# Moving the factorization-machine square sums from Pool and Vector to Scalar, and splitting the last layer-2 tile into two column halves

A Trainium2 kernel in raw Bass, reviewed for correctness before it was run.

## The reference

~~~python
import numpy as np
import jax
import jax.numpy as jnp
def _softmax(x, axis=-1):
    return jax.nn.softmax(x, axis=axis)
def _gelu(x):
    return jax.nn.gelu(x, approximate=True)
def _silu(x):
    return jax.nn.silu(x)
def _sigmoid(x):
    return jax.nn.sigmoid(x)
def _layernorm(x, axis=-1, eps=1e-05):
    m = jnp.mean(x, axis=axis, keepdims=True)
    v = jnp.var(x, axis=axis, keepdims=True)
    return (x - m) / jnp.sqrt(v + eps)
def _scatter_add(tgt, idx, src, axis=0):
    return tgt.at[idx].add(src)
def _segment_sum(src, seg, n):
    return jax.ops.segment_sum(src, seg, n)
kernel_name = 'mk_rec_standalone_d1_rec_r8_88d6e7'
def setup_inputs(seed: int=0):
    np.random.seed(seed)
    _w = jnp.asarray
    def _rec_inputs():
        import jax
        import jax.numpy as jnp
        _rk = jax.random.key(seed)
        r_visual = 0.000121155 + 1.00018 * jax.random.normal(jax.random.fold_in(_rk, 1), (2048, 256), jnp.float32)
        r_user_id = jax.random.randint(jax.random.fold_in(_rk, 2), (2048,), 79, 999919, jnp.int32)
        r_hour = jax.random.randint(jax.random.fold_in(_rk, 3), (2048,), 0, 24, jnp.int32)
        r_scale = jax.random.uniform(jax.random.fold_in(_rk, 4), (2048, 1), jnp.float32, 0.0, 0.999884)
        r_gender = jax.random.randint(jax.random.fold_in(_rk, 5), (2048,), 0, 2, jnp.int32)
        r_age = jax.random.randint(jax.random.fold_in(_rk, 6), (2048,), 0, 8, jnp.int32)
        r_attribute = jax.random.randint(jax.random.fold_in(_rk, 7), (2048,), 0, 40, jnp.int32)
        return (r_visual, r_user_id, r_hour, r_scale, r_gender, r_age, r_attribute)
    r_visual, r_user_id, r_hour, r_scale, r_gender, r_age, r_attribute = _rec_inputs()
    def _L0_rec_setup():
        import jax, jax.numpy as jnp
        import numpy as np
        NUM_USERS = 125000
        NUM_AGES = 8
        NUM_ATTR = 40
        FACE_K = 64
        VISUAL_DIM = 256
        HIDDEN = 512
        BATCH = 2048
        VOCAB = NUM_USERS + 24 + 2 + NUM_AGES + NUM_ATTR
        key = jax.random.key(seed)
        ks = jax.random.split(key, 24)
        s = 0.02
        inp = {'user_id': jax.random.randint(ks[0], (BATCH,), 0, NUM_USERS), 'hour': jax.random.randint(ks[1], (BATCH,), 0, 24), 'visual': jax.random.normal(ks[2], (BATCH, VISUAL_DIM), jnp.float32), 'scale': jax.random.uniform(ks[3], (BATCH, 1), jnp.float32), 'gender': jax.random.randint(ks[4], (BATCH,), 0, 2), 'age': jax.random.randint(ks[5], (BATCH,), 0, NUM_AGES), 'attribute': jax.random.randint(ks[6], (BATCH,), 0, NUM_ATTR), 'user_emb': jax.random.normal(ks[7], (NUM_USERS, FACE_K), jnp.float32) * s, 'hour_emb': jax.random.normal(ks[8], (24, FACE_K), jnp.float32) * s, 'gender_emb': jax.random.normal(ks[9], (2, FACE_K), jnp.float32) * s, 'age_emb': jax.random.normal(ks[10], (NUM_AGES, FACE_K), jnp.float32) * s, 'attr_emb': jax.random.normal(ks[11], (NUM_ATTR, FACE_K), jnp.float32) * s, 'visu_w': jax.random.normal(ks[12], (FACE_K, VISUAL_DIM), jnp.float32) * s, 'visu_b': jnp.zeros((FACE_K,), jnp.float32), 'fm_w': jax.random.normal(ks[13], (2, VOCAB), jnp.float32) * s, 'fm_b': jnp.zeros((2,), jnp.float32), 'w1': jax.random.normal(ks[14], (HIDDEN, 6 * FACE_K), jnp.float32) * s, 'b1': jnp.zeros((HIDDEN,), jnp.float32), 'w2': jax.random.normal(ks[15], (HIDDEN, HIDDEN), jnp.float32) * s, 'b2': jnp.zeros((HIDDEN,), jnp.float32), 'w3': jax.random.normal(ks[16], (2, HIDDEN), jnp.float32) * s, 'b3': jnp.zeros((2,), jnp.float32)}
        return inp
    _L0_rec_all = _L0_rec_setup()
    _L0_rec_in = {k: v for k, v in _L0_rec_all.items() if k in ('user_emb', 'hour_emb', 'gender_emb', 'age_emb', 'attr_emb', 'visu_w', 'visu_b', 'fm_w', 'fm_b', 'w1', 'b1', 'w2', 'b2', 'w3', 'b3')}
    del _L0_rec_all
    return {'r_visual': r_visual, 'r_user_id': r_user_id, 'r_hour': r_hour, 'r_scale': r_scale, 'r_gender': r_gender, 'r_age': r_age, 'r_attribute': r_attribute, 'L0_rec_user_emb': _L0_rec_in['user_emb'], 'L0_rec_hour_emb': _L0_rec_in['hour_emb'], 'L0_rec_gender_emb': _L0_rec_in['gender_emb'], 'L0_rec_age_emb': _L0_rec_in['age_emb'], 'L0_rec_attr_emb': _L0_rec_in['attr_emb'], 'L0_rec_visu_w': _L0_rec_in['visu_w'], 'L0_rec_visu_b': _L0_rec_in['visu_b'], 'L0_rec_fm_w': _L0_rec_in['fm_w'], 'L0_rec_fm_b': _L0_rec_in['fm_b'], 'L0_rec_w1': _L0_rec_in['w1'], 'L0_rec_b1': _L0_rec_in['b1'], 'L0_rec_w2': _L0_rec_in['w2'], 'L0_rec_b2': _L0_rec_in['b2'], 'L0_rec_w3': _L0_rec_in['w3'], 'L0_rec_b3': _L0_rec_in['b3']}
def reference(r_visual, r_user_id, r_hour, r_scale, r_gender, r_age, r_attribute, L0_rec_user_emb, L0_rec_hour_emb, L0_rec_gender_emb, L0_rec_age_emb, L0_rec_attr_emb, L0_rec_visu_w, L0_rec_visu_b, L0_rec_fm_w, L0_rec_fm_b, L0_rec_w1, L0_rec_b1, L0_rec_w2, L0_rec_b2, L0_rec_w3, L0_rec_b3):
    import jax
    import jax.numpy as jnp
    def _L0_rec_ref(user_id, hour, visual, scale, gender, age, attribute, user_emb, hour_emb, gender_emb, age_emb, attr_emb, visu_w, visu_b, fm_w, fm_b, w1, b1, w2, b2, w3, b3):
        import jax, jax.numpy as jnp
        import numpy as np
        NUM_USERS = 125000
        NUM_AGES = 8
        NUM_ATTR = 40
        FACE_K = 64
        VISUAL_DIM = 256
        HIDDEN = 512
        BATCH = 2048
        VOCAB = NUM_USERS + 24 + 2 + NUM_AGES + NUM_ATTR
        B = user_id.shape[0]
        cols = jnp.stack([user_id, NUM_USERS + hour, NUM_USERS + 24 + gender, NUM_USERS + 24 + 2 + age, NUM_USERS + 24 + 2 + NUM_AGES + attribute], axis=1)
        linear_part = fm_w[:, cols].sum(axis=2).T + fm_b
        user = user_emb[user_id]
        hr = hour_emb[hour]
        face = jnp.stack([gender_emb[gender], attr_emb[attribute], age_emb[age]], axis=1)
        face = scale[:, None, :] * jnp.tanh(face)
        embeddings = jnp.concatenate([user[:, None, :], hr[:, None, :], face], axis=1)
        so = jnp.square(embeddings.sum(axis=1)) - jnp.square(embeddings).sum(axis=1)
        second_order = 0.5 * so.sum(axis=1)
        fm = linear_part + second_order[:, None]
        vis = visual @ visu_w.T + visu_b
        x = jnp.concatenate([embeddings.reshape(B, 5 * FACE_K), vis], axis=1)
        x = jax.nn.relu(x @ w1.T + b1)
        x = jax.nn.relu(x @ w2.T + b2)
        x = x @ w3.T + b3
        return jax.nn.softmax(fm + x, axis=1)
    y = _L0_rec_ref(r_user_id, r_hour, r_visual, r_scale, r_gender, r_age, r_attribute, L0_rec_user_emb, L0_rec_hour_emb, L0_rec_gender_emb, L0_rec_age_emb, L0_rec_attr_emb, L0_rec_visu_w, L0_rec_visu_b, L0_rec_fm_w, L0_rec_fm_b, L0_rec_w1, L0_rec_b1, L0_rec_w2, L0_rec_b2, L0_rec_w3, L0_rec_b3)
    return y
_drawn_inputs = setup_inputs
def setup_inputs(seed=0):
    import zlib
    import numpy as np
    out = dict(_drawn_inputs(seed))
    spreads = {'L0_rec_visu_b': (0.0, 0.8),
     'L0_rec_fm_b': (0.0, 0.662),
     'L0_rec_b1': (0.0, 0.8),
     'L0_rec_b2': (0.0, 2.0),
     'L0_rec_b3': (0.0, 0.697)}
    factors = {'r_visual': 8.0,
     'r_scale': 8.0,
     'L0_rec_user_emb': 24.539,
     'L0_rec_hour_emb': 25.325,
     'L0_rec_gender_emb': 8.0,
     'L0_rec_age_emb': 8.0,
     'L0_rec_attr_emb': 8.0,
     'L0_rec_visu_w': 8.0,
     'L0_rec_w1': 8.0,
     'L0_rec_w2': 8.0,
     'L0_rec_fm_w': 8.0}
    for name, (base, spread) in spreads.items():
        noise = np.random.default_rng([zlib.crc32(name.encode()), seed]).standard_normal(out[name].shape)
        drawn = base * np.exp(spread * noise) if base else spread * noise
        out[name] = jnp.asarray(drawn.astype(out[name].dtype))
    for name, factor in factors.items():
        out[name] = (out[name] * factor).astype(out[name].dtype)
    return out
~~~

## The kernel before

This version passed the check below.

~~~python
import concourse.bass as bass
from concourse import mybir
from contextlib import ExitStack
P = 128
ROWS = 2048
GROUP = 256
TILES_PER_GROUP = GROUP // P
GROUPS = ROWS // GROUP
TILES = ROWS // P
EMB = 64
VIS = 256
HIDDEN = 512
KT = HIDDEN // P
FIELD_SIZES = (24, 2, 8, 40)
LOOKUP = sum(FIELD_SIZES)
BIAS_ROWS = 2
ROWS_A = LOOKUP + BIAS_ROWS
ROWS_B = LOOKUP - FIELD_SIZES[0]
ROWS_X = ROWS_A + ROWS_B
USERS = 125000
VOCAB = USERS + LOOKUP
WARM_UP = (10, 5, 3)
FM_COLS = 2 * EMB + 4
FOLD_COLS = 2 * ROWS_X
CONST_COLS = 3
VISW_COLS = 2 * EMB
SMALL_EARLY = FOLD_COLS + CONST_COLS
SMALL_LATE = VISW_COLS + 1 + P
def rec_program(nc, visual, user_ids, lookup_inputs, scale_cols, user_emb, fm_user, hidden1_w, fold_w,
                small_early, small_late, b1_row, lookup_tables, w2, out_rows, out):
    fp32 = mybir.dt.float32
    fp32r = mybir.dt.float32r
    i32 = mybir.dt.int32
    ALU = mybir.AluOpType
    ACT = mybir.ActivationFunctionType
    AX = mybir.AxisListType.X
    ctx = ExitStack()
    with ctx:
        def sb(name, shape, dt=fp32):
            return ctx.enter_context(nc.sbuf_tensor(name, shape, dt))
        def pb(name, shape, dt=fp32):
            return ctx.enter_context(nc.psum_tensor(name, shape, dt))
        def sem(name):
            return ctx.enter_context(nc.semaphore(name))
        def r(ap):
            return ap.bitcast(fp32r)
        ids = sb("ids", [P, TILES], i32)
        lookup_in = sb("lookup_in", [ROWS_X, 2, ROWS], i32)
        codes = lookup_in[:, 0, :]
        scale_b = lookup_in[:, 1, :].bitcast(fp32)
        scale_c = sb("scale_c", [P, TILES])
        vis_in = sb("vis_in", [P, 2, ROWS])
        early = sb("early", [P, SMALL_EARLY])
        late = sb("late", [P, SMALL_LATE])
        fold_t = early[:, 0:FOLD_COLS].rearrange("p (n r) -> p n r", n=2)
        consts = early[:, FOLD_COLS:SMALL_EARLY]
        visw = late[:, 0:VISW_COLS].rearrange("p (k d) -> p k d", k=2)
        visb = late[:, VISW_COLS:VISW_COLS + 1]
        ident = late[:, VISW_COLS + 1:SMALL_LATE]
        b1_sb = sb("b1_sb", [1, HIDDEN + ROWS_X])
        w1_raw = sb("w1_raw", [P, HIDDEN])
        fold_w_sb = sb("fold_w_sb", [P, 2, HIDDEN])
        tab = sb("tab", [ROWS_A, FM_COLS])
        w2_raw = sb("w2_raw", [P, KT, HIDDEN])
        out_b = sb("out_b", [P, 3, HIDDEN])
        b2_b = out_b[:, 0, :]
        w3_b = out_b[:, 1:3, :]
        warm = sb("warm", [P, HIDDEN], mybir.dt.bfloat16)
        w1_hi = sb("w1_hi", [P, HIDDEN])
        w1_lo = sb("w1_lo", [P, HIDDEN])
        w2_hi = sb("w2_hi", [P, KT, HIDDEN])
        w2_lo = sb("w2_lo", [P, KT, HIDDEN])
        fold_hi = sb("fold_hi", [ROWS_X, HIDDEN])
        fold_lo = sb("fold_lo", [ROWS_X, HIDDEN])
        norm_sink = sb("norm_sink", [ROWS_A, 2, EMB])
        tab_hi = sb("tab_hi", [ROWS_A, FM_COLS])
        tab_lo = sb("tab_lo", [ROWS_A, FM_COLS])
        id_neg = sb("id_neg", [P, 2, TILES])
        id_wrap = sb("id_wrap", [P, 2, TILES])
        emb_idx = sb("emb_idx", [P, TILES], i32)
        fm_idx = sb("fm_idx", [P, TILES], i32)
        user_rows = sb("user_rows", [P, TILES, EMB])
        fm_rows = sb("fm_rows", [P, TILES, 2])
        user_pad = sb("user_pad", [P, 2, TILES_PER_GROUP, P])
        sc_hi = sb("sc_hi", [ROWS_X, 2, GROUP])
        sc_raw = sb("sc_raw", [ROWS_X, 2, GROUP])
        sc_part = sb("sc_part", [ROWS_X, 2, GROUP])
        hot_scaled = sb("hot_scaled", [ROWS_X, 2, GROUP])
        hot = sb("hot", [ROWS_A, 2, GROUP])
        xa_hi = sb("xa_hi", [P, 2, GROUP])
        xa_lo = sb("xa_lo", [P, 2, GROUP])
        h_hi = sb("h_hi", [P, 2, KT, GROUP])
        h_lo = sb("h_lo", [P, 2, KT, GROUP])
        face_scaled = sb("face_scaled", [P, 2, TILES_PER_GROUP, EMB])
        fm_sum = sb("fm_sum", [P, TILES, EMB])
        fm_small = sb("fm_small", [P, TILES, 4])
        fm_total = sb("fm_total", [P, TILES, EMB])
        fm_sq = sb("fm_sq", [P, TILES, EMB])
        user_sq = sb("user_sq", [P, TILES, EMB])
        sum_sq = sb("sum_sq", [P, TILES])
        user_norm = sb("user_norm", [P, TILES])
        scale2 = sb("scale2", [P, TILES])
        norms = sb("norms", [P, 4, TILES])
        base_lin = sb("base_lin", [P, TILES, 2])
        base = sb("base", [P, TILES, 2])
        hidden2 = sb("hidden2", [P, 4, HIDDEN])
        dot_sink = sb("dot_sink", [P, 4, 2, HIDDEN])
        mlp = sb("mlp", [P, TILES, 2])
        logits = sb("logits", [P, TILES, 2])
        top = sb("top", [P, TILES])
        shifted = sb("shifted", [P, TILES, 2])
        expd = sb("expd", [P, TILES, 2])
        denom = sb("denom", [P, TILES])
        inv = sb("inv", [P, TILES])
        probs = sb("probs", [P, TILES, 2])
        ps_xa = pb("ps_xa", [P, 512])
        ps_h = [pb(f"ps_h{j}", [P, 2, GROUP]) for j in range(2)]
        ps_fm = pb("ps_fm", [P, 512])
        ps_l2 = [pb(f"ps_l2_{j}", [P, HIDDEN]) for j in range(4)]
        ids_in = sem("ids_in")
        first_in = sem("first_in")
        second_in = sem("second_in")
        rest_in = sem("rest_in")
        vis_first_in = sem("vis_first_in")
        vis_second_in = sem("vis_second_in")
        vis_rest_in = sem("vis_rest_in")
        early_in = sem("early_in")
        late_in = sem("late_in")
        w1_in = sem("w1_in")
        fold_in = sem("fold_in")
        tab_in = sem("tab_in")
        w2_in = [sem(f"w2_in{k}") for k in range(2)]
        out_rows_in = sem("out_rows_in")
        b1_in = sem("b1_in")
        scale_c_in = sem("scale_c_in")
        user_in = [sem(f"user_in{p}") for p in range(2)]
        fm_rows_in = sem("fm_rows_in")
        out_done = sem("out_done")
        dve_step = sem("dve_step")
        act_step = sem("act_step")
        pool_step = sem("pool_step")
        pad_zeroed = sem("pad_zeroed")
        emb_idx_ready = sem("emb_idx_ready")
        fm_idx_ready = sem("fm_idx_ready")
        tables_tanh = sem("tables_tanh")
        fold_done = sem("fold_done")
        fold_hi_done = sem("fold_hi_done")
        fold_lo_done = sem("fold_lo_done")
        w1_hi_done = sem("w1_hi_done")
        w1_lo_done = sem("w1_lo_done")
        w2_hi_done = sem("w2_hi_done")
        w2_lo_done = sem("w2_lo_done")
        tab_hi_done = sem("tab_hi_done")
        tab_lo_done = sem("tab_lo_done")
        warm_zeroed = sem("warm_zeroed")
        dots_done = sem("dots_done")
        pad_ready = sem("pad_ready")
        scale_parts = sem("scale_parts")
        scale_merged = sem("scale_merged")
        hots_ready = sem("hots_ready")
        xa_ready = sem("xa_ready")
        xa_hi_done = sem("xa_hi_done")
        xa_lo_done = sem("xa_lo_done")
        h_ready = sem("h_ready")
        h_hi_done = sem("h_hi_done")
        h_lo_done = sem("h_lo_done")
        fm_ready = sem("fm_ready")
        fm_face_done = sem("fm_face_done")
        fm_taken = sem("fm_taken")
        l2_ready = sem("l2_ready")
        l2_free = sem("l2_free")
        user_norm_done = sem("user_norm_done")
        sum_sq_done = sem("sum_sq_done")
        logits_shifted = sem("logits_shifted")
        exp_done = sem("exp_done")
        probs_done = sem("probs_done")
        LOOP_STEPS = GROUPS - 2
        def cols(g):
            return bass.ds(g * GROUP, GROUP)
        def tiles(g):
            return bass.ds(g * TILES_PER_GROUP, TILES_PER_GROUP)
        block = ctx.enter_context(nc.Block())
        @block.sync
        def _(sp):
            def rows(lo, hi, arrived, vis_arrived):
                sp.dma_start(lookup_in[:, :, lo:hi], lookup_inputs[:, :, lo:hi]).then_inc(arrived, 16)
                sp.dma_start(vis_in[:, :, lo:hi], visual[:, :, lo:hi]).then_inc(vis_arrived, 16)
            sp.dma_start(ids[:], user_ids).then_inc(ids_in, 16)
            sp.dma_start(early[:], small_early).then_inc(early_in, 16)
            sp.dma_start(fold_w_sb[:], fold_w).then_inc(fold_in, 16)
            sp.dma_start(b1_sb[:], b1_row).then_inc(b1_in, 16)
            sp.dma_start(late[:], small_late).then_inc(late_in, 16)
            rows(0, GROUP, first_in, vis_first_in)
            sp.dma_start(w1_raw[:], hidden1_w).then_inc(w1_in, 16)
            rows(GROUP, 2 * GROUP, second_in, vis_second_in)
            for k in range(2):
                sp.dma_start(w2_raw[:, 2 * k:2 * k + 2, :], w2[:, 2 * k:2 * k + 2, :]).then_inc(w2_in[k], 16)
            sp.dma_start(tab[:, 0:2 * EMB + 2], lookup_tables).then_inc(tab_in, 16)
            sp.dma_start(scale_c[:], scale_cols).then_inc(scale_c_in, 16)
            sp.dma_start(out_b[:], out_rows.rearrange("(a j) n -> a j n", a=1)
                         .to_broadcast([P, 3, HIDDEN])).then_inc(out_rows_in, 16)
            for pair in range(1, GROUPS // 2):
                if pair > 1:
                    sp.wait_ge(rest_in, 16 * (pair - 1))
                    sp.wait_ge(vis_rest_in, 16 * (pair - 1))
                rows(pair * 2 * GROUP, (pair + 1) * 2 * GROUP, rest_in, vis_rest_in)
            sp.wait_ge(probs_done, 1)
            sp.dma_start(out, probs[:]).then_inc(out_done, 16)
            sp.wait_ge(out_done, 16)
        @block.gpsimd
        def _(pool):
            nc.gpsimd.memset(user_pad[:], 0.0).then_inc(pad_zeroed, 1)
            pool.wait_ge(emb_idx_ready, 1)
            for t in range(TILES):
                g = t // TILES_PER_GROUP
                if t % TILES_PER_GROUP == 0 and g >= 2:
                    pool.wait_ge(user_in[g % 2], 16 * TILES_PER_GROUP * (g // 2))
                nc.gpsimd.indirect_dma_start(
                    out=user_rows[:, t, :], out_offset=None, in_=user_emb,
                    in_offset=bass.IndirectOffsetOnAxis(ap=emb_idx[:, t:t + 1], axis=0),
                ).then_inc(user_in[g % 2], 16)
            pool.wait_ge(fm_idx_ready, 1)
            for t in range(TILES):
                nc.gpsimd.indirect_dma_start(
                    out=fm_rows[:, t, :], out_offset=None, in_=fm_user,
                    in_offset=bass.IndirectOffsetOnAxis(ap=fm_idx[:, t:t + 1], axis=0),
                ).then_inc(fm_rows_in, 16)
            for p in range(2):
                pool.wait_ge(user_in[p], 16 * TILES // 2)
            nc.gpsimd.tensor_tensor(out=user_sq[:], in0=user_rows[:], in1=user_rows[:],
                                    op=ALU.mult).then_inc(user_norm_done, 1)
            done = 0
            for n, groups in enumerate((GROUPS - 2, GROUPS)):
                part = slice(done * TILES_PER_GROUP, groups * TILES_PER_GROUP)
                done = groups
                pool.wait_ge(fm_taken, groups + 1)
                nc.gpsimd.tensor_tensor(out=fm_total[:, part, :], in0=fm_sum[:, part, :],
                                        in1=user_rows[:, part, :], op=ALU.add).then_inc(pool_step, 1)
                pool.wait_ge(pool_step, n + 1)
                nc.gpsimd.tensor_tensor(out=fm_sq[:, part, :], in0=fm_total[:, part, :],
                                        in1=fm_total[:, part, :], op=ALU.mult).then_inc(sum_sq_done, 1)
        @block.scalar
        def _(act):
            def scale_split(g, parity):
                nc.scalar.activation(r(sc_hi[:, parity, :]), scale_b[:, cols(g)], ACT.Copy)
                nc.scalar.mul(sc_raw[:, parity, :], scale_b[:, cols(g)],
                              consts[0:ROWS_X, 2:3]).then_inc(scale_parts, 1)
            def pad_copy(g, parity):
                act.wait_ge(user_in[parity], pad_level(g, parity))
                nc.scalar.activation(user_pad[:, parity, :, EMB:P], user_rows[:, tiles(g), :],
                                     ACT.Copy).then_inc(pad_ready, 1)
            def pad_level(g, parity):
                return (g - parity) * (16 * TILES_PER_GROUP // 2) + 16 * TILES_PER_GROUP
            act.wait_ge(early_in, 16)
            nc.scalar.activation(fold_t[EMB:P, 0, :], fold_t[EMB:P, 0, :], ACT.Tanh)
            nc.scalar.activation(fold_t[:, 1, :], fold_t[:, 1, :], ACT.Tanh).then_inc(tables_tanh, 1)
            act.wait_ge(first_in, 16)
            scale_split(0, 0)
            act.wait_ge(fold_done, 1)
            nc.scalar.activation(r(fold_hi[:]), ps_l2[0][0:ROWS_X, :], ACT.Copy).then_inc(fold_hi_done, 1)
            act.wait_ge(pad_zeroed, 1)
            pad_copy(0, 0)
            act.wait_ge(w1_in, 16)
            nc.scalar.activation(r(w1_hi[:]), w1_raw[:], ACT.Copy).then_inc(w1_hi_done, 1)
            def w2_split(k):
                nc.scalar.activation(r(w2_hi[:, k, :]), w2_raw[:, k, :], ACT.Copy).then_inc(w2_hi_done, 1)
            act.wait_ge(second_in, 16)
            scale_split(1, 1)
            act.wait_ge(late_in, 16)
            act.wait_ge(xa_ready, 1)
            nc.scalar.activation(r(xa_hi[:, 0, :]), ps_xa[:, 0:GROUP], ACT.Identity,
                                 bias=visb[:, 0:1]).then_inc(xa_hi_done, 1)
            act.wait_ge(w2_in[0], 16)
            w2_split(0)
            w2_split(1)
            act.wait_ge(w2_in[1], 16)
            w2_split(2)
            pad_copy(1, 1)
            w2_split(3)
            def hidden_hi(g, parity):
                for j in range(2):
                    act.wait_ge(h_ready, g * 2 + j + 1)
                    nc.scalar.activation(r(h_hi[:, parity, 2 * j:2 * j + 2, :]), ps_h[j][:],
                                         ACT.Relu).then_inc(h_hi_done, 1)
            hidden_hi(0, 0)
            act.wait_ge(tab_in, 16)
            nc.scalar.activation(tab[:, EMB:2 * EMB], tab[:, EMB:2 * EMB], ACT.Tanh).then_inc(act_step, 1)
            act.wait_ge(act_step, 1)
            nc.scalar.activation(norm_sink[:, 0, :], tab[:, 0:EMB], ACT.Square,
                                 accum_out=tab[:, 2 * EMB + 2:2 * EMB + 3])
            nc.scalar.activation(norm_sink[:, 1, :], tab[:, EMB:2 * EMB], ACT.Square,
                                 accum_out=tab[:, 2 * EMB + 3:2 * EMB + 4]).then_inc(act_step, 1)
            act.wait_ge(act_step, 2)
            nc.scalar.activation(r(tab_hi[:]), tab[:], ACT.Copy).then_inc(tab_hi_done, 1)
            def step(g, parity, codes_ahead):
                nxt = 1 - parity
                act.wait_ge(xa_ready, g + 2)
                nc.scalar.activation(r(xa_hi[:, nxt, :]), ps_xa[:, 0:GROUP], ACT.Identity,
                                     bias=visb[:, 0:1]).then_inc(xa_hi_done, 1)
                if codes_ahead:
                    pad_copy(g + 2, parity)
                    act.wait_ge(rest_in, (g - parity) * 8 + 16)
                    act.wait_ge(scale_merged, g + 1)
                    scale_split(g + 2, parity)
                hidden_hi(g + 1, nxt)
            with act.Fori(0, LOOP_STEPS // 2) as i:
                for parity in range(2):
                    step(i * 2 + parity, parity, True)
            step(GROUPS - 2, 0, False)
            act.wait_ge(logits_shifted, 1)
            nc.scalar.activation(expd[:], shifted[:], ACT.Exp).then_inc(exp_done, 1)
        @block.vector
        def _(dve):
            linked = [0]
            def link(ins):
                linked[0] += 1
                ins.then_inc(dve_step, 1)
                dve.wait_ge(dve_step, linked[0])
            nc.vector.memset(warm[:], 0.0).then_inc(warm_zeroed, 1)
            dve.wait_ge(ids_in, 16)
            for n, (size, idx, ready) in enumerate(((USERS, emb_idx, emb_idx_ready), (VOCAB, fm_idx, fm_idx_ready))):
                link(nc.vector.tensor_scalar(id_neg[:, n, :], ids[:], 0.0, float(size), ALU.is_lt, ALU.mult))
                link(nc.vector.tensor_tensor(id_wrap[:, n, :], id_neg[:, n, :], ids[:], ALU.add))
                nc.vector.tensor_scalar(idx[:], id_wrap[:, n, :], 0.0, float(size - 1), ALU.max,
                                        ALU.min).then_inc(ready, 1)
            nc.vector.memset(inv[:], 0.0).then_inc(l2_free, 4)
            nc.vector.memset(denom[:], 0.0).then_inc(dots_done, 4)
            nc.vector.memset(top[:], 0.0).then_inc(fm_taken, 1)
            def make_hots(g, parity):
                dve.wait_ge(scale_parts, g + 1)
                nc.vector.scalar_tensor_tensor(out=sc_part[:, parity, :], in0=sc_hi[:, parity, :],
                                               scalar=consts[0:ROWS_X, 1:2], in1=sc_raw[:, parity, :],
                                               op0=ALU.mult, op1=ALU.add).then_inc(scale_merged, 1)
                nc.vector.tensor_scalar(r(hot[:, parity, :]), codes[0:ROWS_A, cols(g)],
                                        consts[0:ROWS_A, 0:1], None, ALU.is_equal)
                dve.wait_ge(scale_merged, g + 1)
                nc.vector.scalar_tensor_tensor(out=r(hot_scaled[:, parity, :]), in0=codes[:, cols(g)],
                                               scalar=consts[0:ROWS_X, 0:1], in1=sc_part[:, parity, :],
                                               op0=ALU.is_equal, op1=ALU.mult).then_inc(hots_ready, 1)
            def inputs_lo(g, parity):
                dve.wait_ge(xa_hi_done, g + 1)
                nc.vector.scalar_tensor_tensor(out=r(xa_lo[:, parity, :]), in0=ps_xa[:, 0:GROUP],
                                               scalar=visb[:, 0:1], in1=xa_hi[:, parity, :],
                                               op0=ALU.add, op1=ALU.subtract).then_inc(xa_lo_done, 1)
            def hidden_lo(g, parity):
                for j in range(2):
                    dve.wait_ge(h_hi_done, g * 2 + j + 1)
                    nc.vector.scalar_tensor_tensor(out=r(h_lo[:, parity, 2 * j:2 * j + 2, :]), in0=ps_h[j][:],
                                                   scalar=0.0, in1=h_hi[:, parity, 2 * j:2 * j + 2, :],
                                                   op0=ALU.max, op1=ALU.subtract).then_inc(h_lo_done, 1)
            def fm_take(g, parity):
                dve.wait_ge(fm_ready, g + 1)
                ps = ps_fm[:, 0:TILES_PER_GROUP * FM_COLS].rearrange("p (t c) -> p t c", c=FM_COLS)
                nc.vector.tensor_copy(fm_small[:, tiles(g), :], ps[:, :, 2 * EMB:FM_COLS])
                for t in range(TILES_PER_GROUP):
                    last = nc.vector.tensor_scalar(face_scaled[:, parity, t, :], ps[:, t, EMB:2 * EMB],
                                                   scale_c[:, bass.ds(g * TILES_PER_GROUP + t, 1)], None, ALU.mult)
                last.then_inc(fm_face_done, 1)
                dve.wait_ge(fm_face_done, g + 1)
                nc.vector.tensor_tensor(out=fm_sum[:, tiles(g), :], in0=ps[:, :, 0:EMB],
                                        in1=face_scaled[:, parity, :, :], op=ALU.add).then_inc(fm_taken, 1)
            def output_dots(g, parity, t):
                slot = 2 * parity + t
                dve.wait_ge(l2_ready, g * 2 + t + 1)
                dve.wait_ge(dots_done, g * 2 + t + 1)
                nc.vector.tensor_tensor(out=hidden2[:, slot, :], in0=ps_l2[slot][:], in1=b2_b,
                                        op=ALU.add).then_inc(l2_free, 1)
                dve.wait_ge(l2_free, g * 2 + t + 5)
                for j in range(2):
                    last = nc.vector.scalar_tensor_tensor(
                        out=dot_sink[:, slot, j, :], in0=hidden2[:, slot, :], scalar=0.0, in1=w3_b[:, j, :],
                        op0=ALU.max, op1=ALU.mult, accum_out=mlp[:, bass.ds(g * 2 + t, 1), j])
                last.then_inc(dots_done, 1)
            dve.wait_ge(first_in, 16)
            make_hots(0, 0)
            dve.wait_ge(fold_hi_done, 1)
            nc.vector.tensor_tensor(r(fold_lo[:]), ps_l2[0][0:ROWS_X, :], fold_hi[:],
                                    ALU.subtract).then_inc(fold_lo_done, 1)
            dve.wait_ge(w1_hi_done, 1)
            nc.vector.tensor_tensor(r(w1_lo[:]), w1_raw[:], w1_hi[:], ALU.subtract).then_inc(w1_lo_done, 1)
            def w2_rest(k):
                dve.wait_ge(w2_hi_done, k + 1)
                nc.vector.tensor_tensor(r(w2_lo[:, k, :]), w2_raw[:, k, :], w2_hi[:, k, :],
                                        ALU.subtract).then_inc(w2_lo_done, 1)
            inputs_lo(0, 0)
            for k in range(KT):
                w2_rest(k)
            hidden_lo(0, 0)
            dve.wait_ge(second_in, 16)
            make_hots(1, 1)
            dve.wait_ge(tab_hi_done, 1)
            nc.vector.tensor_tensor(r(tab_lo[:]), tab[:], tab_hi[:], ALU.subtract).then_inc(tab_lo_done, 1)
            dve.wait_ge(scale_c_in, 16)
            dve.wait_ge(out_rows_in, 16)
            def step(g, parity):
                nxt = 1 - parity
                inputs_lo(g + 1, nxt)
                output_dots(g, parity, 0)
                fm_take(g, parity)
                dve.wait_ge(rest_in, (g - parity) * 8 + 16)
                make_hots(g + 2, parity)
                hidden_lo(g + 1, nxt)
                output_dots(g, parity, 1)
            with dve.Fori(0, LOOP_STEPS // 2) as i:
                for parity in range(2):
                    step(i * 2 + parity, parity)
            inputs_lo(GROUPS - 1, 1)
            fm_take(GROUPS - 2, 0)
            dve.wait_ge(user_norm_done, 1)
            nc.vector.reduce_sum(user_norm[:], user_sq[:], axis=AX)
            nc.vector.tensor_tensor(scale2[:], scale_c[:], scale_c[:], ALU.mult)
            output_dots(GROUPS - 2, 0, 0)
            fm_take(GROUPS - 1, 1)
            hidden_lo(GROUPS - 1, 1)
            dve.wait_ge(fm_rows_in, 16 * TILES)
            dve.wait_ge(fm_taken, GROUPS + 1)
            nc.vector.tensor_tensor(base_lin[:], fm_small[:, :, 0:2], fm_rows[:], ALU.add)
            nc.vector.tensor_tensor(norms[:, 0, :], user_norm[:], fm_small[:, :, 2], ALU.add)
            link(nc.vector.tensor_tensor(norms[:, 1, :], scale2[:], fm_small[:, :, 3], ALU.mult))
            nc.vector.tensor_tensor(norms[:, 2, :], norms[:, 0, :], norms[:, 1, :], ALU.add)
            dve.wait_ge(sum_sq_done, 2)
            link(nc.vector.reduce_sum(sum_sq[:], fm_sq[:], axis=AX))
            output_dots(GROUPS - 2, 0, 1)
            link(nc.vector.tensor_tensor(norms[:, 3, :], sum_sq[:], norms[:, 2, :], ALU.subtract))
            for j in range(2):
                last = nc.vector.scalar_tensor_tensor(out=base[:, :, j], in0=norms[:, 3, :], scalar=0.5,
                                                      in1=base_lin[:, :, j], op0=ALU.mult, op1=ALU.add)
            link(last)
            output_dots(GROUPS - 1, 1, 0)
            output_dots(GROUPS - 1, 1, 1)
            dve.wait_ge(dots_done, 4 + TILES)
            link(nc.vector.tensor_tensor(logits[:], mlp[:], base[:], ALU.add))
            link(nc.vector.tensor_tensor(top[:], logits[:, :, 0], logits[:, :, 1], ALU.max))
            both = lambda x: x[:].rearrange("p (t a) -> p t a", a=1).to_broadcast([P, TILES, 2])
            nc.vector.tensor_tensor(shifted[:], logits[:], both(top), ALU.subtract).then_inc(logits_shifted, 1)
            dve.wait_ge(exp_done, 1)
            link(nc.vector.tensor_tensor(denom[:], expd[:, :, 0], expd[:, :, 1], ALU.add))
            link(nc.vector.reciprocal(inv[:], denom[:]))
            nc.vector.tensor_tensor(probs[:], expd[:], both(inv), ALU.mult).then_inc(probs_done, 1)
        @block.tensor
        def _(pe):
            def front(g, parity):
                pe.wait_ge(pad_ready, g + 1)
                for t in range(TILES_PER_GROUP):
                    nc.tensor.transpose(ps_xa[:, t * P:(t + 1) * P], user_pad[:, parity, t, :], ident[:])
                for k in range(2):
                    last = nc.tensor.matmul(ps_xa[0:EMB, 0:GROUP], visw[:, k, :], vis_in[:, k, cols(g)],
                                            start=(k == 0), stop=(k == 1))
                last.then_inc(xa_ready, 1)
            def layer1_tables(m, parity, start=True):
                o = ps_h[m // 2][:, m % 2, :]
                mc = slice(m * P, (m + 1) * P)
                nc.tensor.matmul(o, r(fold_hi[:, mc]), r(hot_scaled[:, parity, :]), start=start, stop=False)
                nc.tensor.matmul(o, r(fold_lo[0:ROWS_A, mc]), r(hot_scaled[0:ROWS_A, parity, :]),
                                 start=False, stop=False)
            def layer1_hi(m, parity):
                o = ps_h[m // 2][:, m % 2, :]
                mc = slice(m * P, (m + 1) * P)
                nc.tensor.matmul(o, r(w1_hi[:, mc]), r(xa_hi[:, parity, :]), start=False, stop=False)
                nc.tensor.matmul(o, r(w1_lo[:, mc]), r(xa_hi[:, parity, :]), start=False, stop=False)
            def layer1_lo(m, parity, stop=True):
                last = nc.tensor.matmul(ps_h[m // 2][:, m % 2, :], r(w1_hi[:, m * P:(m + 1) * P]),
                                        r(xa_lo[:, parity, :]), start=False, stop=stop)
                if m % 2 == 1:
                    last.then_inc(h_ready, 1)
            def layer1(g, parity):
                pe.wait_ge(hots_ready, g + 1)
                pe.wait_ge(xa_lo_done, g + 1)
                for m in range(KT):
                    layer1_tables(m, parity)
                    layer1_hi(m, parity)
                    layer1_lo(m, parity)
            def lookups(g, parity):
                pe.wait_ge(tab_lo_done, 1)
                pe.wait_ge(hots_ready, g + 1)
                pe.wait_ge(fm_taken, g + 1)
                for t in range(TILES_PER_GROUP):
                    o = ps_fm[:, t * FM_COLS:(t + 1) * FM_COLS]
                    h = r(hot[:, parity, t * P:(t + 1) * P])
                    nc.tensor.matmul(o, h, r(tab_hi[:]), start=True, stop=False)
                    last = nc.tensor.matmul(o, h, r(tab_lo[:]), start=False, stop=True)
                last.then_inc(fm_ready, 1)
            def layer2(g, parity, t):
                pe.wait_ge(l2_free, g * 2 + t + 1)
                o = ps_l2[2 * parity + t][:]
                tc = slice(t * P, (t + 1) * P)
                for k in range(KT):
                    if t == 0 and k % 2 == 0:
                        pe.wait_ge(h_lo_done, g * 2 + k // 2 + 1)
                    hi = r(h_hi[:, parity, k, tc])
                    lo = r(h_lo[:, parity, k, tc])
                    nc.tensor.matmul(o, hi, r(w2_hi[:, k, :]), start=(k == 0), stop=False)
                    nc.tensor.matmul(o, hi, r(w2_lo[:, k, :]), start=False, stop=False)
                    last = nc.tensor.matmul(o, lo, r(w2_hi[:, k, :]), start=False, stop=(k == KT - 1))
                last.then_inc(l2_ready, 1)
            def keep_warm(count):
                for _ in range(count):
                    nc.tensor.matmul(ps_l2[3][:], warm[:, 0:P], warm[:], start=True, stop=True)
            pe.wait_ge(warm_zeroed, 1)
            keep_warm(WARM_UP[0])
            pe.wait_ge(tables_tanh, 1)
            pe.wait_ge(fold_in, 16)
            o = ps_l2[0][0:ROWS_X, :]
            for n in range(2):
                nc.tensor.matmul(o, fold_t[:, n, :], fold_w_sb[:, n, :], start=(n == 0), stop=False)
            pe.wait_ge(b1_in, 16)
            nc.tensor.matmul(o, b1_sb[:, HIDDEN:HIDDEN + ROWS_X], b1_sb[:, 0:HIDDEN], start=False,
                             stop=True).then_inc(fold_done, 1)
            keep_warm(WARM_UP[1])
            pe.wait_ge(late_in, 16)
            pe.wait_ge(vis_first_in, 16)
            front(0, 0)
            pe.wait_ge(fold_lo_done, 1)
            pe.wait_ge(hots_ready, 1)
            for m in range(KT):
                layer1_tables(m, 0, start=(m % 2 == 0))
            pe.wait_ge(w1_lo_done, 1)
            pe.wait_ge(xa_hi_done, 1)
            for m in range(KT):
                layer1_hi(m, 0)
            pe.wait_ge(xa_lo_done, 1)
            for m in range(KT):
                layer1_lo(m, 0, stop=(m % 2 == 1))
            keep_warm(WARM_UP[2])
            pe.wait_ge(vis_second_in, 16)
            front(1, 1)
            def step(g, parity):
                layer2(g, parity, 0)
                lookups(g, parity)
                layer1(g + 1, 1 - parity)
                layer2(g, parity, 1)
                if parity == 0:
                    pe.wait_ge(vis_rest_in, g * 8 + 16)
                front(g + 2, parity)
            pe.wait_ge(w2_lo_done, KT)
            with pe.Fori(0, LOOP_STEPS // 2) as i:
                for parity in range(2):
                    step(i * 2 + parity, parity)
            lookups(GROUPS - 2, 0)
            layer2(GROUPS - 2, 0, 0)
            lookups(GROUPS - 1, 1)
            layer1(GROUPS - 1, 1)
            layer2(GROUPS - 2, 0, 1)
            layer2(GROUPS - 1, 1, 0)
            layer2(GROUPS - 1, 1, 1)
def kernel(r_visual, r_user_id, r_hour, r_scale, r_gender, r_age, r_attribute, L0_rec_user_emb,
           L0_rec_hour_emb, L0_rec_gender_emb, L0_rec_age_emb, L0_rec_attr_emb, L0_rec_visu_w,
           L0_rec_visu_b, L0_rec_fm_w, L0_rec_fm_b, L0_rec_w1, L0_rec_b1, L0_rec_w2, L0_rec_b2,
           L0_rec_w3, L0_rec_b3):
    import numpy as np
    import concourse.bacc as bacc
    from concourse.bass_utils import run_bass_kernel_spmd
    f32 = np.float32
    visual = np.asarray(r_visual).T.reshape(2, P, ROWS).transpose(1, 0, 2)
    by_tile = lambda a: np.asarray(a).reshape(TILES, P).T
    ids = [np.asarray(a)[None, :] for a in (r_hour, r_gender, r_age, r_attribute)]
    repeated = [np.repeat(a, n, axis=0) for a, n in zip(ids, FIELD_SIZES)]
    code_rows = np.concatenate(repeated + [np.zeros((BIAS_ROWS, ROWS), ids[0].dtype)] + repeated[1:])
    scale = np.asarray(r_scale).reshape(1, ROWS)
    scale_rows = np.concatenate([np.ones((FIELD_SIZES[0], ROWS), f32), np.repeat(scale, ROWS_B, axis=0),
                                 np.ones((BIAS_ROWS, ROWS), f32), np.repeat(scale, ROWS_B, axis=0)])
    lookup_inputs = np.stack([code_rows, scale_rows.view(np.int32)], axis=1)
    numbers = [np.arange(n) for n in FIELD_SIZES]
    consts = np.zeros((P, CONST_COLS), f32)
    consts[0:ROWS_X, 0] = np.concatenate(numbers + [np.zeros(BIAS_ROWS)] + numbers[1:])
    consts[0:ROWS_A, 1] = 1.0
    consts[ROWS_A:ROWS_X, 1] = -1.0
    consts[ROWS_A:ROWS_X, 2] = 1.0
    w1t = np.asarray(L0_rec_w1).T
    user_w, hour_w, gender_w, attr_w, age_w, vis_w = (w1t[n * EMB:(n + 1) * EMB] for n in range(6))
    fold_w = np.stack([np.concatenate([hour_w, age_w]), np.concatenate([gender_w, attr_w])], axis=1)
    hour, gender, age, attr = (np.asarray(a) for a in (L0_rec_hour_emb, L0_rec_gender_emb,
                                                       L0_rec_age_emb, L0_rec_attr_emb))
    starts = np.cumsum((0,) + FIELD_SIZES)
    fold_tables = np.zeros((P, 2, ROWS_X), f32)
    lookup_tables = np.zeros((ROWS_A, 2 * EMB + 2), f32)
    for n, (table, top, pair) in enumerate(((hour, 0, 0), (gender, 0, 1), (age, EMB, 0), (attr, EMB, 1))):
        at = starts[n]
        fold_tables[top:top + EMB, pair, at:at + len(table)] = table.T
        lookup_tables[at:at + len(table), min(n, 1) * EMB:(min(n, 1) + 1) * EMB] = table
        if n:
            at += ROWS_A - FIELD_SIZES[0]
            fold_tables[top:top + EMB, pair, at:at + len(table)] = table.T
    fm_rows = np.asarray(L0_rec_fm_w).T
    lookup_tables[0:LOOKUP, 2 * EMB:] = fm_rows[USERS:]
    lookup_tables[LOOKUP, 2 * EMB:] = L0_rec_fm_b
    lookup_tables[LOOKUP + 1, 2 * EMB:] = L0_rec_b3
    b1_row = np.zeros((1, HIDDEN + ROWS_X), f32)
    b1_row[0, 0:HIDDEN] = L0_rec_b1
    b1_row[0, HIDDEN + LOOKUP] = 1.0
    visu_w = np.asarray(L0_rec_visu_w).T.reshape(2, P, EMB).transpose(1, 0, 2)
    visu_b = np.concatenate([np.asarray(L0_rec_visu_b), np.zeros(EMB, f32)])[:, None]
    arrays = {
        "visual": visual,
        "user_ids": by_tile(r_user_id),
        "lookup_inputs": lookup_inputs,
        "scale_cols": by_tile(r_scale),
        "user_emb": L0_rec_user_emb,
        "fm_user": fm_rows,
        "hidden1_w": np.concatenate([vis_w, user_w]),
        "fold_w": fold_w,
        "small_early": np.concatenate([fold_tables.reshape(P, -1), consts], axis=1),
        "small_late": np.concatenate([visu_w.reshape(P, -1), visu_b, np.eye(P, dtype=f32)], axis=1),
        "b1_row": b1_row,
        "lookup_tables": lookup_tables,
        "w2": np.asarray(L0_rec_w2).T.reshape(KT, P, HIDDEN).transpose(1, 0, 2),
        "out_rows": np.concatenate([np.asarray(L0_rec_b2)[None, :], L0_rec_w3]),
    }
    arrays = {name: np.ascontiguousarray(a) for name, a in arrays.items()}
    nc = bacc.Bacc("TRN2", target_bir_lowering=False, num_devices=1)
    aps = [nc.dram_tensor(name, a.shape, mybir.dt.from_np(a.dtype), kind="ExternalInput").ap()
           for name, a in arrays.items()]
    out = nc.dram_tensor("out", (P, TILES, 2), mybir.dt.float32, kind="ExternalOutput").ap()
    rec_program(nc, *aps, out)
    result = run_bass_kernel_spmd(nc, [arrays], core_ids=[0])
    return result.results[0]["out"].transpose(1, 0, 2).reshape(ROWS, 2)
~~~

## The change

The change shortens the tail of the kernel. Pool now only forms `fm_total`, one group at a time. ScalarE produces the user norms and the squared-sum norms with `ACT.Square` and `accum_out`, so the large Pool squares and the two Vector reductions go away. The last layer-2 tile is computed as two 256-column halves in two PSUM banks, so that Vector takes the first half's dot products while TensorE works on the second.

~~~diff
--- before.py
+++ after.py
@@ -9,8 +9,9 @@
 TILES = ROWS // P
 EMB = 64
 VIS = 256
 HIDDEN = 512
+HALF = HIDDEN // 2
 KT = HIDDEN // P
 FIELD_SIZES = (24, 2, 8, 40)
 LOOKUP = sum(FIELD_SIZES)
 BIAS_ROWS = 2
@@ -94,10 +95,10 @@
         face_scaled = sb("face_scaled", [P, 2, TILES_PER_GROUP, EMB])
         fm_sum = sb("fm_sum", [P, TILES, EMB])
         fm_small = sb("fm_small", [P, TILES, 4])
         fm_total = sb("fm_total", [P, TILES, EMB])
-        fm_sq = sb("fm_sq", [P, TILES, EMB])
-        user_sq = sb("user_sq", [P, TILES, EMB])
+        square_sink = sb("square_sink", [P, 4, EMB])
+        tail_dots = sb("tail_dots", [P, 1, 2])
         sum_sq = sb("sum_sq", [P, TILES])
         user_norm = sb("user_norm", [P, TILES])
         scale2 = sb("scale2", [P, TILES])
         norms = sb("norms", [P, 4, TILES])
@@ -137,9 +138,8 @@
         fm_rows_in = sem("fm_rows_in")
         out_done = sem("out_done")
         dve_step = sem("dve_step")
         act_step = sem("act_step")
-        pool_step = sem("pool_step")
         pad_zeroed = sem("pad_zeroed")
         emb_idx_ready = sem("emb_idx_ready")
         fm_idx_ready = sem("fm_idx_ready")
         tables_tanh = sem("tables_tanh")
@@ -169,17 +169,21 @@
         fm_taken = sem("fm_taken")
         l2_ready = sem("l2_ready")
         l2_free = sem("l2_free")
         user_norm_done = sem("user_norm_done")
+        totals_ready = sem("totals_ready")
         sum_sq_done = sem("sum_sq_done")
+        halves_done = sem("halves_done")
         logits_shifted = sem("logits_shifted")
         exp_done = sem("exp_done")
         probs_done = sem("probs_done")
         LOOP_STEPS = GROUPS - 2
         def cols(g):
             return bass.ds(g * GROUP, GROUP)
         def tiles(g):
             return bass.ds(g * TILES_PER_GROUP, TILES_PER_GROUP)
+        def tail_bank(half):
+            return ps_l2[3] if half == 0 else ps_l2[0]
         block = ctx.enter_context(nc.Block())
         @block.sync
         def _(sp):
             def rows(lo, hi, arrived, vis_arrived):
@@ -226,20 +230,12 @@
                     in_offset=bass.IndirectOffsetOnAxis(ap=fm_idx[:, t:t + 1], axis=0),
                 ).then_inc(fm_rows_in, 16)
             for p in range(2):
                 pool.wait_ge(user_in[p], 16 * TILES // 2)
-            nc.gpsimd.tensor_tensor(out=user_sq[:], in0=user_rows[:], in1=user_rows[:],
-                                    op=ALU.mult).then_inc(user_norm_done, 1)
-            done = 0
-            for n, groups in enumerate((GROUPS - 2, GROUPS)):
-                part = slice(done * TILES_PER_GROUP, groups * TILES_PER_GROUP)
-                done = groups
-                pool.wait_ge(fm_taken, groups + 1)
-                nc.gpsimd.tensor_tensor(out=fm_total[:, part, :], in0=fm_sum[:, part, :],
-                                        in1=user_rows[:, part, :], op=ALU.add).then_inc(pool_step, 1)
-                pool.wait_ge(pool_step, n + 1)
-                nc.gpsimd.tensor_tensor(out=fm_sq[:, part, :], in0=fm_total[:, part, :],
-                                        in1=fm_total[:, part, :], op=ALU.mult).then_inc(sum_sq_done, 1)
+            with pool.Fori(0, GROUPS) as g:
+                pool.wait_ge(fm_taken, g + 2)
+                nc.gpsimd.tensor_tensor(out=fm_total[:, tiles(g), :], in0=fm_sum[:, tiles(g), :],
+                                        in1=user_rows[:, tiles(g), :], op=ALU.add).then_inc(totals_ready, 1)
         @block.scalar
         def _(act):
             def scale_split(g, parity):
                 nc.scalar.activation(r(sc_hi[:, parity, :]), scale_b[:, cols(g)], ACT.Copy)
@@ -248,8 +244,14 @@
             def pad_copy(g, parity):
                 act.wait_ge(user_in[parity], pad_level(g, parity))
                 nc.scalar.activation(user_pad[:, parity, :, EMB:P], user_rows[:, tiles(g), :],
                                      ACT.Copy).then_inc(pad_ready, 1)
+            def norms_of(rows, norm, g, sink, done):
+                for t in range(TILES_PER_GROUP):
+                    last = nc.scalar.activation(square_sink[:, sink + t, :],
+                                                rows[:, bass.ds(g * TILES_PER_GROUP + t, 1), :], ACT.Square,
+                                                accum_out=norm[:, bass.ds(g * TILES_PER_GROUP + t, 1)])
+                last.then_inc(done, 1)
             def pad_level(g, parity):
                 return (g - parity) * (16 * TILES_PER_GROUP // 2) + 16 * TILES_PER_GROUP
             act.wait_ge(early_in, 16)
             nc.scalar.activation(fold_t[EMB:P, 0, :], fold_t[EMB:P, 0, :], ACT.Tanh)
@@ -291,8 +293,10 @@
             nc.scalar.activation(norm_sink[:, 1, :], tab[:, EMB:2 * EMB], ACT.Square,
                                  accum_out=tab[:, 2 * EMB + 3:2 * EMB + 4]).then_inc(act_step, 1)
             act.wait_ge(act_step, 2)
             nc.scalar.activation(r(tab_hi[:]), tab[:], ACT.Copy).then_inc(tab_hi_done, 1)
+            for g in range(2):
+                norms_of(user_rows, user_norm, g, 0, user_norm_done)
             def step(g, parity, codes_ahead):
                 nxt = 1 - parity
                 act.wait_ge(xa_ready, g + 2)
                 nc.scalar.activation(r(xa_hi[:, nxt, :]), ps_xa[:, 0:GROUP], ACT.Identity,
@@ -302,12 +306,18 @@
                     act.wait_ge(rest_in, (g - parity) * 8 + 16)
                     act.wait_ge(scale_merged, g + 1)
                     scale_split(g + 2, parity)
                 hidden_hi(g + 1, nxt)
+                if codes_ahead:
+                    act.wait_ge(user_norm_done, g + 2)
+                    norms_of(user_rows, user_norm, g + 2, 0, user_norm_done)
             with act.Fori(0, LOOP_STEPS // 2) as i:
                 for parity in range(2):
                     step(i * 2 + parity, parity, True)
             step(GROUPS - 2, 0, False)
+            with act.Fori(0, GROUPS) as g:
+                act.wait_ge(totals_ready, g + 1)
+                norms_of(fm_total, sum_sq, g, 2, sum_sq_done)
             act.wait_ge(logits_shifted, 1)
             nc.scalar.activation(expd[:], shifted[:], ACT.Exp).then_inc(exp_done, 1)
         @block.vector
         def _(dve):
@@ -405,31 +415,50 @@
                 for parity in range(2):
                     step(i * 2 + parity, parity)
             inputs_lo(GROUPS - 1, 1)
             fm_take(GROUPS - 2, 0)
-            dve.wait_ge(user_norm_done, 1)
-            nc.vector.reduce_sum(user_norm[:], user_sq[:], axis=AX)
-            nc.vector.tensor_tensor(scale2[:], scale_c[:], scale_c[:], ALU.mult)
             output_dots(GROUPS - 2, 0, 0)
             fm_take(GROUPS - 1, 1)
             hidden_lo(GROUPS - 1, 1)
+            nc.vector.tensor_tensor(scale2[:], scale_c[:], scale_c[:], ALU.mult)
             dve.wait_ge(fm_rows_in, 16 * TILES)
             dve.wait_ge(fm_taken, GROUPS + 1)
             nc.vector.tensor_tensor(base_lin[:], fm_small[:, :, 0:2], fm_rows[:], ALU.add)
-            nc.vector.tensor_tensor(norms[:, 0, :], user_norm[:], fm_small[:, :, 2], ALU.add)
+            dve.wait_ge(user_norm_done, GROUPS)
+            link(nc.vector.tensor_tensor(norms[:, 0, :], user_norm[:], fm_small[:, :, 2], ALU.add))
             link(nc.vector.tensor_tensor(norms[:, 1, :], scale2[:], fm_small[:, :, 3], ALU.mult))
-            nc.vector.tensor_tensor(norms[:, 2, :], norms[:, 0, :], norms[:, 1, :], ALU.add)
-            dve.wait_ge(sum_sq_done, 2)
-            link(nc.vector.reduce_sum(sum_sq[:], fm_sq[:], axis=AX))
+            nc.vector.tensor_tensor(norms[:, 2, :], norms[:, 0, :], norms[:, 1, :],
+                                    ALU.add).then_inc(dve_step, 1)
             output_dots(GROUPS - 2, 0, 1)
+            output_dots(GROUPS - 1, 1, 0)
+            linked[0] += 1
+            dve.wait_ge(dve_step, linked[0])
+            dve.wait_ge(sum_sq_done, GROUPS)
             link(nc.vector.tensor_tensor(norms[:, 3, :], sum_sq[:], norms[:, 2, :], ALU.subtract))
             for j in range(2):
                 last = nc.vector.scalar_tensor_tensor(out=base[:, :, j], in0=norms[:, 3, :], scalar=0.5,
                                                       in1=base_lin[:, :, j], op0=ALU.mult, op1=ALU.add)
-            link(last)
-            output_dots(GROUPS - 1, 1, 0)
-            output_dots(GROUPS - 1, 1, 1)
-            dve.wait_ge(dots_done, 4 + TILES)
+            last.then_inc(dve_step, 1)
+            linked[0] += 1
+            for half in range(2):
+                hc = slice(half * HALF, (half + 1) * HALF)
+                dve.wait_ge(l2_ready, TILES + half)
+                nc.vector.tensor_tensor(out=hidden2[:, 3, hc], in0=tail_bank(half)[:, 0:HALF],
+                                        in1=b2_b[:, hc], op=ALU.add).then_inc(l2_free, 1)
+                dve.wait_ge(l2_free, 4 + TILES + half)
+                for j in range(2):
+                    last = nc.vector.scalar_tensor_tensor(
+                        out=dot_sink[:, 3, j, hc], in0=hidden2[:, 3, hc], scalar=0.0, in1=w3_b[:, j, hc],
+                        op0=ALU.max, op1=ALU.mult,
+                        accum_out=(mlp[:, TILES - 1, j:j + 1] if half else tail_dots[:, 0, j:j + 1]))
+                last.then_inc(halves_done, 1)
+                if half == 0:
+                    dve.wait_ge(halves_done, 1)
+                    dve.wait_ge(dve_step, linked[0])
+                    link(nc.vector.tensor_tensor(base[:, TILES - 1, :], base[:, TILES - 1, :],
+                                                 tail_dots[:, 0, :], ALU.add))
+            dve.wait_ge(dots_done, 3 + TILES)
+            dve.wait_ge(halves_done, 2)
             link(nc.vector.tensor_tensor(logits[:], mlp[:], base[:], ALU.add))
             link(nc.vector.tensor_tensor(top[:], logits[:, :, 0], logits[:, :, 1], ALU.max))
             both = lambda x: x[:].rearrange("p (t a) -> p t a", a=1).to_broadcast([P, TILES, 2])
             nc.vector.tensor_tensor(shifted[:], logits[:], both(top), ALU.subtract).then_inc(logits_shifted, 1)
@@ -541,9 +570,20 @@
             lookups(GROUPS - 1, 1)
             layer1(GROUPS - 1, 1)
             layer2(GROUPS - 2, 0, 1)
             layer2(GROUPS - 1, 1, 0)
-            layer2(GROUPS - 1, 1, 1)
+            tc = slice(P, 2 * P)
+            for half in range(2):
+                pe.wait_ge(l2_free, TILES if half == 0 else TILES + 1)
+                hc = slice(half * HALF, (half + 1) * HALF)
+                o = tail_bank(half)[:, 0:HALF]
+                for k in range(KT):
+                    hi = r(h_hi[:, 1, k, tc])
+                    nc.tensor.matmul(o, hi, r(w2_hi[:, k, hc]), start=(k == 0), stop=False)
+                    nc.tensor.matmul(o, hi, r(w2_lo[:, k, hc]), start=False, stop=False)
+                    last = nc.tensor.matmul(o, r(h_lo[:, 1, k, tc]), r(w2_hi[:, k, hc]), start=False,
+                                            stop=(k == KT - 1))
+                last.then_inc(l2_ready, 1)
 def kernel(r_visual, r_user_id, r_hour, r_scale, r_gender, r_age, r_attribute, L0_rec_user_emb,
            L0_rec_hour_emb, L0_rec_gender_emb, L0_rec_age_emb, L0_rec_attr_emb, L0_rec_visu_w,
            L0_rec_visu_b, L0_rec_fm_w, L0_rec_fm_b, L0_rec_w1, L0_rec_b1, L0_rec_w2, L0_rec_b2,
            L0_rec_w3, L0_rec_b3):
~~~

## The check

The check is the build for the chip, then a run in the instruction-level simulator with its race detector on. The run must end, and the outputs must be finite and agree with the reference within bounds. The ways it can end:

A. it passes
B. a data race: two accesses to the same memory (SBUF, PSUM or DRAM) that nothing orders, a PSUM bank conflict among them
C. a semaphore race: a wait that different increments can meet, or an increment or clear that is not ordered with a wait and can change what the wait sees
D. deadlock or hang: instructions wait on each other for ever, whether the build finds the cycle, the simulator stops, or the run times out
E. NaN or inf turns up in an output or on the way
F. wrong values: finite, but they differ from the reference by more than the check allows
G. a read of memory that was never written or still holds another tile's data, or an access out of bounds
H. the build refuses the kernel: no space, an operand or instruction that the hardware rules do not allow, or a check of the builder such as low-precision accumulation
I. the chip stops the program with an error

## The review, before the run

**PSUM banks of the split tile.** Layer-2 tile n uses bank n mod 4, and `l2_free` reads 4 + n + 1 once tile n has been taken.
- Half 0 writes `ps_l2[3]`, last used by tile 11. Its wait for `TILES` = 16 = 4 + 12 is right.
- Half 1 writes `ps_l2[0]`, last used by tile 12. Its wait for 17 = 4 + 13 is right.
- Vector reads bank 3 while TensorE writes bank 0, so there is no bank conflict. Only the written columns `0:HALF` are read.
- `h_lo` of group 7 was already awaited in `layer2(GROUPS - 1, 1, 0)`.

**Counts.**
- `l2_ready` is 15 after tile 14, then 16 and 17. Vector waits for `TILES + half`.
- `l2_free` is 19 after tile 14, then 20 and 21. Vector waits for `4 + TILES + half`.
- `dots_done` ends at 4 + 15 = 19 = `3 + TILES`, and `halves_done` ends at 2.
- `user_norm_done` gets 2 increments before the loop and 6 inside it, 8 = `GROUPS`.
- `totals_ready` and `sum_sq_done` get 8 each.
- Pool's `fm_taken >= g + 2` matches the initial 1 plus one per group.
- The two hand-made `dve_step` increments are each paired with `linked[0] += 1`.

**Deadlock.** ACT's tail loop needs `totals_ready` 8, then `fm_taken` 9, then `fm_take(GROUPS - 1, 1)`, then `lookups(GROUPS - 1, 1)`. None of these needs anything ACT does after `hidden_hi` of the last group. No cycle.

**Same-engine reuse on Vector.**
- The halves reuse `hidden2[:, 3]` and `dot_sink[:, 3]` without the old `dots_done` wait. Tile 14's wait on `l2_free` follows tile 11's dots in the same queue and covers them.
- `scale2` is covered by the new `link` on `norms[:, 0, :]`.
- `base[:, TILES - 1, :]` is updated after both `halves_done` and `dve_step`.

**Same-engine reuse on Scalar.** This deserves the least trust. `norms_of` writes `square_sink[:, sink + t, :]`, so each call fills the same two slots.
- Inside the main loop, `act.wait_ge(user_norm_done, g + 2)` stands before the reuse.
- Before the loop, `for g in range(2): norms_of(user_rows, user_norm, g, 0, user_norm_done)` has no wait. Group 1's t = 0 write hits slot 0 with only one ACTIVATE between it and group 0's write.
- The tail `act.Fori(0, GROUPS)` rewrites slots 2 and 3 on all eight trips. Its only wait is `totals_ready`, which Pool raises without regard to ACT.

No semaphore tells ACT that its earlier write has landed. The VectorE page of the Trainium skill shows that queue order alone does not make a same-engine dependency safe, though its case is a read after a write. The rest of this kernel never relies on queue order for ACT or Vector scratch. `norm_sink` has one slot per instruction, and `dot_sink` has a slot per `j` and per tile modulo 4, where `output_dots` has a `dots_done` guard. A detector that wants completion before an overlapping write will report `square_sink`. One that counts program order for writes will not. No line closes this.

**Shapes.** `square_sink[:, sink + t, :]` is [P, 64], while `rows[:, bass.ds(..., 1), :]` is [P, 1, 64]. The element counts agree, but a strict shape comparison in the builder would refuse it. The `accum_out` views are [P, 1], as elsewhere.

**Reads of unwritten memory.** `accum_out` overwrites, as the unwritten columns of `tab` showed in the passing version. `user_norm`, `sum_sq` and `tail_dots` therefore need no clearing.

**Cross-engine data.** `user_rows` is awaited by `pad_copy` before ACT squares it, and by Pool's `user_in` waits. `fm_sum` is guarded by `fm_taken`, and `fm_total` by `totals_ready`.

**Numerics.** The formula is unchanged and summed in fp32. The half sums are added through `base`, which only reorders the additions. Space is smaller than before.

Chances: A 39%, B 45%, C 2%, D 2%, E 1%, F 2%, G 1%, H 7%, I 1%.

Forecast: B

## The result

The version failed with a data race.

~~~text
RaceCondition: Single-core race (core 0)
WRITE(square_sink) without proper synchronization with prior op WRITE(square_sink) which is Activation instruction #22, but this WRITE is only synchronized with Activation instructions through #20.
Prior Instruction I-252 : ACT Activation out=[dt.float32@square_sink_set:[[256, 128], [1, 64]], dt.float32@user_norm_set:[[16, 128], [1, 1]]] in=[dt.float32@user_rows_set:[[1024, 128], [1, 64]], 0, 1, 0] func=ActivationFunctionType.Square 
Current Instruction I-254 : ACT Activation out=[dt.float32@square_sink_set:[[256, 128], [1, 64]], dt.float32@user_norm_set+2:[[16, 128], [1, 1]]] in=[dt.float32@user_rows_set+128:[[1024, 128], [1, 64]], 0, 1, 0] func=ActivationFunctionType.Square 
~~~

## The repair

A later version passed the same check. Against the failing version:

~~~diff
--- before.py
+++ after.py
@@ -246,6 +246,7 @@
                 nc.scalar.activation(user_pad[:, parity, :, EMB:P], user_rows[:, tiles(g), :],
                                      ACT.Copy).then_inc(pad_ready, 1)
             def norms_of(rows, norm, g, sink, done):
+                act.wait_ge(done, g)
                 for t in range(TILES_PER_GROUP):
                     last = nc.scalar.activation(square_sink[:, sink + t, :],
                                                 rows[:, bass.ds(g * TILES_PER_GROUP + t, 1), :], ACT.Square,
@@ -308,7 +309,6 @@
                     scale_split(g + 2, parity)
                 hidden_hi(g + 1, nxt)
                 if codes_ahead:
-                    act.wait_ge(user_norm_done, g + 2)
                     norms_of(user_rows, user_norm, g + 2, 0, user_norm_done)
             with act.Fori(0, LOOP_STEPS // 2) as i:
                 for parity in range(2):
~~~

## Which parts matter

Each of these was run through the same check:

- only the part of the repair at lines 249 to 249 (from `for t in range(TILES_PER_GROUP):`) of the failing version: passed the check
- only the part of the repair at lines 311 to 311 (from `act.wait_ge(user_norm_done, g + 2)`) of the failing version: failed with a data race, as before

## Why

The fault is a missing wait between two calls of the new helper `norms_of`. The lines are:

- `for g in range(2):` with `norms_of(user_rows, user_norm, g, 0, user_norm_done)`, placed before the main loop
- `last = nc.scalar.activation(square_sink[:, sink + t, :],`, inside the helper

With `sink` equal to 0, every call writes slots 0 and 1 of `square_sink`. The first call (g = 0) and the second (g = 1) run one after the other with no wait between them. `last.then_inc(done, 1)` raises the semaphore, but ACT does not wait for it before g = 1.

The tool's message fits this pair. The prior instruction writes `user_norm_set` at offset 0 and reads `user_rows_set` at offset 0, so it is g = 0, t = 0. The current one writes `user_norm_set+2` and reads `user_rows_set+128`. Column g * 2 + t = 2 and 128 = 2 tiles of 64 elements, so it is g = 1, t = 0. Both write `square_sink_set` with no offset, which is slot 0.

The numbers #20 and #22 can be counted in the code, taking ACT's activations (the `mul` of each `scale_split` included) from 1:

- the two Tanh on `fold_t` are 1 and 2, and the first `scale_split` is 3 and 4
- `fold_hi`, the first `pad_copy` and `w1_hi` are 5 to 7
- the second `scale_split` is 8 and 9, and `xa_hi` is 10
- the four `w2_split` and the second `pad_copy` are 11 to 15
- `hidden_hi(0, 0)` is 16 and 17
- the Tanh on `tab` is 18, and the two `norm_sink` squares are 19 and 20
- `tab_hi` is 21, and the first square of g = 0 is 22

ACT's last wait on its own work is `act.wait_ge(act_step, 2)`, which the second `norm_sink` square satisfies. That is #20. Number 22 comes later, so the new write to slot 0 is not known to follow it. Issue order on ACT does not count for the detector as completion.

The repair adds `act.wait_ge(done, g)` at the head of `norms_of`. The semaphore rises once per finished group, on the t = 1 square, so the value g means that groups 0 to g - 1 are done. For g = 0 the wait is met at once. For g = 1 it holds ACT until the second square of group 0 has completed. ACT has then already issued every increment it waits for, so the wait cannot deadlock. It is a real ordering of the two writes and does not hide the report by renaming or splitting the buffer.

The other part removes `act.wait_ge(user_norm_done, g + 2)` from the loop. The helper, called there with g + 2, now makes the same wait, so the line is redundant. The full repair passed without it. The part runs show that the added line is the cure: it passed alone with the old wait still in place, and the removal alone failed with a data race as before.

The tail loop `norms_of(fm_total, sum_sq, g, 2, sum_sq_done)` has the same shape. It rewrites slots 2 and 3 on each trip, and its only wait is on `totals_ready`, which Pool raises without regard to ACT's squares. The added line covers it too. The printed report stops at the earlier pair, and no run isolates the tail, so whether it would have been reported by itself is not settled. A separate wait at the first place only is not run.

## On a chip

Nothing shown points to harm on a chip. No line reads `square_sink`, and the wanted results go through `accum_out` to a different column for each tile, so either order of the two overlapping writes leaves the same outputs. This rests on the code; no chip run is shown.

## The review in hindsight

The review was right in letter and place. The deciding step was to ask, for each scratch slot that is used again, which wait tells the engine that its earlier write has landed. It compared three call sites and found a wait at one: "Before the loop, `for g in range(2): norms_of(user_rows, user_norm, g, 0, user_norm_done)` has no wait. Group 1's t = 0 write hits slot 0 with only one ACTIVATE between it and group 0's write." That is the pair the tool named.

It was also useful to notice that `norm_sink` has one slot per instruction and `dot_sink` a `dots_done` guard. The habits of the passing kernel hinted at what the detector demands.

The review left the rule open, between a detector that wants completion and one that accepts program order, and put 39% on a pass. The message answers that question: it speaks of being synchronized with ACT only "through #20". The shape doubt about `square_sink[:, sink + t, :]` did not materialise, since the report shows both operands as 128 by 64 patterns.

## What to carry to other kernels

When work moves to an engine other than TensorE with a throwaway output, treat that output as a buffer like any other: the race check counts overlapping writes to it even if nobody reads it and one engine issues both. For each such slot written again, find an explicit drain, or a wait on a semaphore raised by the earlier write, by a later instruction that the same in-order compute engine executes, or by another engine that has itself waited for the write. If a helper is called from several places, put the wait inside the helper: here one call site had it and the call before the loop did not.
